# A change to a kernel

A Trainium2 kernel in Tile. Each change is traced through the code before it is run; then its result is given, and at the end why.

## The reference

~~~python
import numpy as np
import jax
import jax.numpy as jnp
def _softmax(x, axis=-1):
    return jax.nn.softmax(x, axis=axis)
def _gelu(x):
    return jax.nn.gelu(x, approximate=True)
def _silu(x):
    return jax.nn.silu(x)
def _sigmoid(x):
    return jax.nn.sigmoid(x)
def _layernorm(x, axis=-1, eps=1e-05):
    m = jnp.mean(x, axis=axis, keepdims=True)
    v = jnp.var(x, axis=axis, keepdims=True)
    return (x - m) / jnp.sqrt(v + eps)
def _scatter_add(tgt, idx, src, axis=0):
    return tgt.at[idx].add(src)
def _segment_sum(src, seg, n):
    return jax.ops.segment_sum(src, seg, n)
kernel_name = 'mk_gnn_preln_d2_gnn_r8_c01074'
def setup_inputs(seed: int=0):
    np.random.seed(seed)
    _w = jnp.asarray
    def _rec_inputs():
        import jax
        import jax.numpy as jnp
        _gk = jax.random.key(seed)
        x = -0.0005121 + 1.001 * jax.random.normal(jax.random.fold_in(_gk, 1), (12500, 64), jnp.float32)
        _s = jax.random.randint(jax.random.fold_in(_gk, 2), (100000,), 0, 12500, jnp.int32)
        _d = jax.random.randint(jax.random.fold_in(_gk, 3), (100000,), 0, 12500, jnp.int32)
        _loop = jnp.arange(12500, dtype=jnp.int32)
        src = jnp.concatenate([_s, _d, _loop])
        dst = jnp.concatenate([_d, _s, _loop])
        _o = jnp.argsort(dst, stable=True)
        src = src[_o]
        dst = dst[_o]
        edge_attr_8 = 0.000398945 + 1.00003 * jax.random.normal(jax.random.fold_in(_gk, 12), (212500, 8), jnp.float32)
        edge_type_16 = jax.random.randint(jax.random.fold_in(_gk, 14), (212500,), 0, 16, jnp.int32)
        return (x, src, dst, edge_attr_8, edge_type_16)
    x, src, dst, edge_attr_8, edge_type_16 = _rec_inputs()
    def _L0_gnn_setup():
        import jax, jax.numpy as jnp
        import numpy as np
        N_NODES = 6250
        N_EDGES = 100000
        D_IN = 64
        D_OUT = 64
        NUM_RELS = 16
        key = jax.random.key(seed)
        k1, k2, k3, k4, k5 = jax.random.split(key, 5)
        feat = jax.random.normal(k1, (N_NODES, D_IN), dtype=jnp.float32)
        weight = jax.random.normal(k2, (NUM_RELS, D_IN, D_OUT), dtype=jnp.float32) * 0.05
        src = jax.random.randint(k3, (N_EDGES,), 0, N_NODES, dtype=jnp.int32)
        dst = jax.random.randint(k4, (N_EDGES,), 0, N_NODES, dtype=jnp.int32)
        etypes = jax.random.randint(k5, (N_EDGES,), 0, NUM_RELS, dtype=jnp.int32)
        return {'feat': feat, 'weight': weight, 'src': src, 'dst': dst, 'etypes': etypes}
    _L0_gnn_all = _L0_gnn_setup()
    _L0_gnn_in = {k: v for k, v in _L0_gnn_all.items() if k in ('weight',)}
    del _L0_gnn_all
    def _L1_gnn_setup():
        import jax, jax.numpy as jnp
        import numpy as np
        N_NODES = 6250
        E_EDGES = 100000
        IN_F = 64
        OUT_F = 64
        EDGE_F = 8
        key = jax.random.key(seed)
        ks = jax.random.split(key, 6)
        x = jax.random.normal(ks[0], (N_NODES, IN_F), dtype=jnp.float32)
        edge_index = jax.random.randint(ks[1], (2, E_EDGES), 0, N_NODES, dtype=jnp.int64)
        edge_attr = jax.random.normal(ks[2], (E_EDGES, EDGE_F), dtype=jnp.float32)
        fan_in1 = 2 * IN_F + EDGE_F
        W1 = jax.random.normal(ks[3], (fan_in1, OUT_F), dtype=jnp.float32) / np.sqrt(fan_in1)
        b1 = jnp.zeros((OUT_F,), dtype=jnp.float32)
        W2 = jax.random.normal(ks[4], (OUT_F, OUT_F), dtype=jnp.float32) / np.sqrt(OUT_F)
        b2 = jnp.zeros((OUT_F,), dtype=jnp.float32)
        return {'x': x, 'edge_index': edge_index, 'edge_attr': edge_attr, 'W1': W1, 'b1': b1, 'W2': W2, 'b2': b2}
    _L1_gnn_all = _L1_gnn_setup()
    _L1_gnn_in = {k: v for k, v in _L1_gnn_all.items() if k in ('W1', 'b1', 'W2', 'b2')}
    del _L1_gnn_all
    return {'x': x, 'src': src, 'dst': dst, 'edge_attr_8': edge_attr_8, 'edge_type_16': edge_type_16, 'L0_gnn_weight': _L0_gnn_in['weight'], 'L1_gnn_W1': _L1_gnn_in['W1'], 'L1_gnn_b1': _L1_gnn_in['b1'], 'L1_gnn_W2': _L1_gnn_in['W2'], 'L1_gnn_b2': _L1_gnn_in['b2']}
def reference(x, src, dst, edge_attr_8, edge_type_16, L0_gnn_weight, L1_gnn_W1, L1_gnn_b1, L1_gnn_W2, L1_gnn_b2):
    import jax
    import jax.numpy as jnp
    def _L0_gnn_ref(feat, weight, src, dst, etypes):
        import jax, jax.numpy as jnp
        import numpy as np
        N_NODES = 6250
        N_EDGES = 100000
        D_IN = 64
        D_OUT = 64
        NUM_RELS = 16
        num_rels = weight.shape[0]
        h_src = feat[src]
        msg = jnp.zeros((h_src.shape[0], weight.shape[2]), dtype=feat.dtype)
        for r in range(num_rels):
            mask = etypes == r
            msg = msg + h_src * mask[:, None].astype(feat.dtype) @ weight[r]
        out = jax.ops.segment_sum(msg, dst, num_segments=feat.shape[0])
        return out
    def _L1_gnn_ref(x, edge_index, edge_attr, W1, b1, W2, b2):
        import jax, jax.numpy as jnp
        import numpy as np
        N_NODES = 6250
        E_EDGES = 100000
        IN_F = 64
        OUT_F = 64
        EDGE_F = 8
        src, dst = (edge_index[0], edge_index[1])
        msg_input = jnp.concatenate([x[src], x[dst], edge_attr], axis=1)
        h = jax.nn.relu(msg_input @ W1 + b1)
        msg = h @ W2 + b2
        out = jax.ops.segment_sum(msg, dst, num_segments=x.shape[0])
        return out
    edge_index = jnp.stack([src, dst])
    h = jnp.maximum(_layernorm(x, axis=-1), 0.0)
    x = x + _L0_gnn_ref(h, L0_gnn_weight, src, dst, edge_type_16)
    h = jnp.maximum(_layernorm(x, axis=-1), 0.0)
    x = x + _L1_gnn_ref(h, edge_index, edge_attr_8, L1_gnn_W1, L1_gnn_b1, L1_gnn_W2, L1_gnn_b2)
    return x
_drawn_inputs = setup_inputs
def setup_inputs(seed=0):
    import zlib
    import numpy as np
    out = dict(_drawn_inputs(seed))
    spreads = {'L1_gnn_b1': (0.0, 0.1), 'L1_gnn_b2': (0.0, 0.1)}
    factors = {}
    for name, (base, spread) in spreads.items():
        noise = np.random.default_rng([zlib.crc32(name.encode()), seed]).standard_normal(out[name].shape)
        drawn = base * np.exp(spread * noise) if base else spread * noise
        out[name] = jnp.asarray(drawn.astype(out[name].dtype))
    for name, factor in factors.items():
        out[name] = (out[name] * factor).astype(out[name].dtype)
    return out
~~~

## The kernel

This version passes the check below. Parts that the changes do not touch are left out, as marked.

~~~python
from contextlib import ExitStack, contextmanager
import numpy as np
import concourse.bacc as bacc
import concourse.bass as bass
import concourse.tile as tile
from concourse import mybir
from concourse._compat import with_exitstack
from concourse.bass_utils import run_bass_kernel_spmd
from concourse.masks import make_identity, make_upper_triangular
F32 = mybir.dt.float32
BF16 = mybir.dt.bfloat16
I32 = mybir.dt.int32
AF = mybir.ActivationFunctionType
ALU = mybir.AluOpType
AX = mybir.AxisListType
# ... lines 16 to 18 left out
P = 128
N = 12500
D = 64
R = 16
EA = 8
E = 212500
EPS = 1e-5
NB = -(-N // P)
LB = 14
# ... lines 28 to 32 left out
NT = 1664
EP = NT * P
PAD_DST = N
DA = D + 1
G = 4
W = 40
WT = 12
RW = R * WT
RH = R // 2
HW = RH * WT
AHEAD = 128
AHEAD2 = AHEAD + 28
NGR = NT // G
NTR = -(-E // P)
NTC = -(-(E - N) // P)
NGC = -(-NTC // G)
ROW = 208
# ... lines 50 to 55 stand in the diff
LROW = 416
LWIN = 672
LN = 32
LPARTS = EP // (P * LROW)
LOOPS_UPTO = [0, 2560, 5632, 8704, NB * P]
SRC = 1 << 14
MOVE = 1 << 19
# ... lines 63 to 73 stand in the diff
GS2 = 17
SLACK = 2
SN = BS * P
NFIN = NB // BS + 1
BLOCKS = [(BS * k, BS) for k in range(NFIN - 2)] + [(NB - 2, 1), (NB - 1, 1)]
# ... lines 79 to 92 stand in the diff
            most.append((x + ahead, ahead))
# ... lines 94 to 99 stand in the diff
        least.append((q * P * LROW, LOOPS_UPTO[q]))
# ... lines 101 to 107 stand in the diff
NG = NT // P
SB = 8
NS = -(-((EP + NB * (P - 1)) // P) // SB) * SB
NSB = NS // SB
CH = 17
assert NSB % CH == 0
JT = -(-NS // P)
REC = 4 + EA
def bc(ap, axis, n, shape):
# ... lines 117 to 123 stand in the diff
    keep = ctx.enter_context(tc.tile_pool(name="keep", bufs=1))
    dram = ctx.enter_context(tc.tile_pool(name="dram", bufs=1, space=DRAM))
    h_rows = dram.tile([NB * P, D], F32, name="h_rows")
    a_rows = dram.tile([NB * P, D], F32, name="a_rows")
    b_rows = dram.tile([NW, D], F32, name="b_rows")
    dst_l = dram.tile([NGR, G * P], BF16, name="dst_l")
    edges_c = dram.tile([EC * 2, 1], I32, name="edges_c")
    t_loop = dram.tile([NB * P, 1], F32, name="t_loop")
# ... lines 132 to 134 left out
    G_.iota(iota_n, pattern=[[1, P]], base=0, channel_multiplier=0, allow_small_or_imprecise_dtypes=True)
    eps = keep.tile([P, 1], F32, name="eps")
    V.memset(eps, EPS)
    x_sb = keep.tile([P, NB * D], F32, name="x_sb")
    x3 = x_sb.rearrange("p (b d) -> p b d", d=D)
    tail = N - (NB - 1) * P
    def load_x(b0, Q):
        full = min(b0 + LB, NB - 1)
        Q.dma_start(x3[:, b0:full, :], x[b0 * P : full * P].rearrange("(b p) d -> p b d", p=P))
        if b0 + LB == NB:
# ... lines 145 to 151 stand in the diff
    iota_s = keep.tile([P, RW], F32, name="iota_s")
    G_.iota(iota_s, pattern=[[1, RW]], base=0, channel_multiplier=0, allow_small_or_imprecise_dtypes=True)
    neg_w = keep.tile([W, 1], F32, name="neg_w")
    G_.iota(neg_w, pattern=[[0, 1]], base=0, channel_multiplier=-1, allow_small_or_imprecise_dtypes=True)
    def stats(pool, x_b, nb, name):
        st = pool.tile([P, nb, 6], F32, name=f"{name}_st")
        mv = pool.tile([P, nb, 2], F32, name=f"{name}_mv")
        rs = pool.tile([P, 2, nb], F32, name=f"{name}_rs")
        for k in range(nb):
            V.bn_stats(st[:, k, :], x_b[:, k, :])
        for k in range(nb):
            V.bn_aggr(mv[:, k, :], st[:, k, :])
        S.activation(rs[:, 0, :], mv[:, :, 1], AF.Sqrt, bias=eps, scale=1.0)
        V.reciprocal(rs[:, 1, :], rs[:, 0, :])
        return mv, rs[:, 1, :]
    def layer_norm(pool, b0, nb, name):
        shape = [P, nb, D]
        mv, rs = stats(pool, x3[:, b0 : b0 + nb, :], nb, name)
        h = pool.tile(shape, F32, name=f"{name}_h")
        V.tensor_tensor(h, x3[:, b0 : b0 + nb, :], bc(mv[:, :, 0], 2, D, shape), op=ALU.subtract)
        V.scalar_tensor_tensor(h, h, 0.0, bc(rs, 2, D, shape), op0=ALU.max, op1=ALU.mult)
# ... lines 173 to 186 left out
    def front(pool, xf):
        for k, nb in enumerate(FRONT):
            j0 = sum(FRONT[:k])
            x_b = xf[:, j0 : j0 + nb, :]
            mv, rs = stats(pool, x_b, nb, "r")
            off = pool.tile([P, nb], F32, name="r_off")
            last = V.scalar_tensor_tensor(off, mv[:, :, 0], -1.0, rs, op0=ALU.mult, op1=ALU.mult)
# ... lines 194 to 203 left out
    def in_order():
        with ExitStack() as c2:
            own = c2.enter_context(tc.tile_pool(name="own", bufs=1))
            land = c2.enter_context(tc.tile_pool(name="land", bufs=14))
            c3 = c2.enter_context(ExitStack())
            prep = c3.enter_context(tc.tile_pool(name="prep", bufs=2))
# ... lines 210 to 225 left out
            V_, S_, T_, Q_, P_ = (InOrder(e) for e in (V, S, T, nc.sync, G_))
            def load_rows(c, Q):
                firsts = first_of(rows_c[c], Q)
                w = prep.tile([P, 3, WIN + 1], I32, name="c_in")
                Q.dma_start(w, rows_c[c])
                return w, firsts
            def first_of(rows, Q):
                d = prep.tile([P // 2, 2], I32, name="r_first")
                Q.dma_start(d, rows[:, 0, :1].rearrange("(h p) o -> p (h o)", h=2))
# ... lines 235 to 240 stand in the diff
            src_c = own.tile([P, UPTO[-1]], I32, name="src_c")
            rsel = own.tile([P, RH], F32, name="rsel")
            G_.iota(rsel, pattern=[[2, RH]], base=0, channel_multiplier=0, allow_small_or_imprecise_dtypes=True)
            V.tensor_single_scalar(rsel[D:], rsel[D:], 1.0, op=ALU.add)
            place_c = own.tile([P // 2, PARTS, 2], F32, name="place_c")
            G_.iota(
                place_c,
                pattern=[[P * ROW, PARTS], [ROW, 2]],
                base=0,
                channel_multiplier=2 * ROW,
                allow_small_or_imprecise_dtypes=True,
# ... lines 252 to 276 stand in the diff
            for t in hid:
# ... lines 278 to 284 stand in the diff
            def weights_of_attributes():
                for t in b_win:
                    Q_.dma_start(t[W:, :], w1[2 * D :])
                    yield
            def local_targets():
                n = NGR // RB
                d = prep.tile([n, RB, G * P], I32, name="local_d", bufs=1)
                f = prep.tile([n, RB], I32, name="local_f", bufs=1)
                o = prep.tile([n, RB, G * P], BF16, name="local_o", bufs=1)
                Q_.dma_start(d, dst[:EP].rearrange("(n g e) -> n g e", n=n, g=RB))
                Q_.dma_start(f, first.rearrange("(n g) -> n g", n=n))
                yield from rest(8)
                for g in range(RB):
                    V_.tensor_tensor(o[:, g, :], d[:, g, :], f[:, g : g + 1].to_broadcast([n, G * P]), op=ALU.subtract)
                    yield
                Q_.dma_start(dst_l.rearrange("(n g) e -> n g e", n=n), o)
                Q_.dma_start(src_i, src_t)
# ... lines 302 to 323 left out
            def compact(c, rows, V, rest):
                d0 = prep.tile([P, 1], F32, name="c_d0")
                few = prep.tile([P, 1], F32, name="c_few")
                rows, firsts = rows
                at = prep.tile([P // 2, 2], F32, name="c_at")
                to = prep.tile([P // 2, 2], I32, name="c_to")
                f = prep.tile([P, 3, WIN + 1], F32, name="c_f", bufs=1)
                v = prep.tile([P, WIN], I32, name="c_v", bufs=1)
                move = prep.tile([P, WIN], I32, name="c_move", bufs=1)
                w = prep.tile([P, CL, 2], I32, name="c_out")
                dst_w, src_w, typ_w = rows[:, 0, :], rows[:, 1, :WIN], rows[:, 2, :WIN]
                past, m, word = f[:, 0, :], f[:, 1, :WIN], f[:, 2, :WIN]
                V.tensor_copy(d0, dst_w[:, :1])
                V.tensor_scalar(past, dst_w, d0, None, op0=ALU.subtract)
                yield
                V.tensor_tensor(m, past[:, 1:], past[:, :WIN], op=ALU.is_equal)
                V.tensor_tensor(m, m, past[:, :WIN], op=ALU.mult)
                yield
                V.tensor_scalar(word, typ_w, 1.0, 0.0, op0=ALU.add, op1=ALU.max)
                V.tensor_scalar(word, word, float(R + 1), float(SRC), op0=ALU.min, op1=ALU.mult)
                yield
                V.tensor_tensor(word, word, src_w, op=ALU.add)
                V.scalar_tensor_tensor(v, m, float(MOVE), word, op0=ALU.mult, op1=ALU.add)
                yield
                V.tensor_single_scalar(next(odds_of), past[:, WIN - 1 : WIN], float(WIN - 1 - CL), op=ALU.is_gt)
                V.tensor_single_scalar(few, past[:, ROW : ROW + 1], float(ROW - CL), op=ALU.is_lt)
                V.scalar_tensor_tensor(
                    next(odds_of), dst_w[:, ROW : ROW + 1], float(N), few, op0=ALU.is_lt, op1=ALU.mult
                )
                V.tensor_tensor(at, place_c[:, c, :], firsts, op=ALU.subtract)
                V.tensor_scalar(at, at, 0.0, float(EC - CL), op0=ALU.max, op1=ALU.min)
                V.tensor_single_scalar(to, at, 2.0, op=ALU.mult)
                yield
                for k in range(5):
                    n = 1 << k
                    V.tensor_single_scalar(move, v, MOVE << k, op=ALU.bitwise_and)
                    V.copy_predicated(v[:, : WIN - n], move[:, n:], v[:, n:])
                    yield
                V.tensor_single_scalar(w[:, :, 0], v[:, :CL], MOVE - 1, op=ALU.bitwise_and)
                V.tensor_single_scalar(move[:, :CL], v[:, :CL], 19, op=ALU.logical_shift_right)
                yield
                V.tensor_scalar(w[:, :, 1], move[:, :CL], d0, None, op0=ALU.add)
                yield from rest(8)
                yield from store(edges_c, to, w.rearrange("p c k -> p (c k)"), rest)
            def store(table, to, rows, rest, pause=16):
                for half in range(2):
                    P_.indirect_dma_start(
                        out=table[:, :],
                        out_offset=bass.IndirectOffsetOnAxis(ap=to[:, half : half + 1], axis=0),
                        in_=rows[half * P // 2 : (half + 1) * P // 2],
# ... lines 374 to 379 stand in the diff
                return w, first_of(rows_l[q], Q_)
            def loops(q, rows, pauses=(8, 16)):
                d0 = prep.tile([P, 1], F32, name="l_d0")
                few = prep.tile([P, 1], F32, name="l_few")
                rows, firsts = rows
                to = prep.tile([P // 2, 2], I32, name="l_to")
                f = prep.tile([P, 4, LWIN + 1], F32, name="l_f", bufs=1)
                top = prep.tile([P, LN], F32, name="l_top")
                top_i = prep.tile([P, LN], I32, name="l_top_i")
# ... lines 389 to 391 left out
                V_.tensor_scalar(past, dst_w, d0, None, op0=ALU.subtract)
                yield
                V_.tensor_tensor(ends, past[:, 1:], past[:, :LWIN], op=ALU.subtract)
                yield
                V_.tensor_scalar(typ, typ_w, 1.0, 0.0, op0=ALU.add, op1=ALU.max)
# ... lines 397 to 432 left out
            def load_tiles(c, Q):
                b0, b1 = UPTO[c], UPTO[c + 1]
                n = b1 - b0
                q = prep.tile([PMAX // 2, 2, P, 2], I32, name="t_in")
                row = prep.tile([1, 2, PMAX], I32, name="t_row")
                words = edges_c[2 * P * b0 : 2 * P * b1, :]
                Q.dma_start(q[: n // 2], words.rearrange("(r i e w) o -> r i e (w o)", i=2, e=P, w=2))
                Q.dma_start(row[:, 0, :n], words.rearrange("(t x) o -> o t x", x=2 * P)[:, :, 1])
                Q.dma_start(row[:, 1, :n], step_c[b0:b1].unsqueeze(0))
                return q, row
            def codes(c, q, row, psA, V, S, T, rest):
                b0, nt = UPTO[c], UPTO[c + 1] - UPTO[c]
                n = nt // 2
                i_ = prep.tile([PMAX // 2, 3, 2, P], I32, name="t_i", bufs=1)
                f = prep.tile([PMAX // 2, 3, 2, P], F32, name="t_f", bufs=1)
                most = prep.tile([PMAX // 2, 1], F32, name="t_most")
                code = prep.tile([P, PMAX], F32, name="code")
# ... lines 450 to 455 stand in the diff
                V.tensor_single_scalar(rel, word, 14, op=ALU.logical_shift_right)
                yield
                V.tensor_single_scalar(sf, low, float(N - 1), op=ALU.min)
                V.tensor_single_scalar(even, rel, 1, op=ALU.bitwise_and)
                yield
                V.tensor_tensor(d, q[:n, :, :, 1], bc(first_d, 2, P, [n, 2, P]), op=ALU.subtract)
                V.tensor_tensor(most[:n], d[:, 0, P - 1 :], d[:, 1, P - 1 :], op=ALU.max)
                V.tensor_single_scalar(next(odds_of)[:n], most[:n], float(WT), op=ALU.is_ge)
                yield
                V.scalar_tensor_tensor(d, rel, float(WT // 2), d, op0=ALU.mult, op1=ALU.add)
                V.scalar_tensor_tensor(d, even, -float(HW - WT // 2), d, op0=ALU.mult, op1=ALU.add)
                yield
# ... lines 468 to 473 stand in the diff
                V.tensor_tensor(places[:, :nt], row[:, 0, :nt], row[:, 1, :nt], op=ALU.subtract)
                V.tensor_scalar(
                    places[:, :nt], places[:, :nt], 0.0, float(SN + AHEAD - WT), op0=ALU.max, op1=ALU.min
                )
                yield from rest(2)
                yield from take(bank)
                turned = psA.tile([P, 2, 2, PMAX // 2], F32, name="hT", bufs=1)
                for k, t in enumerate((sf, d)):
# ... lines 482 to 485 left out
                V.tensor_copy(src_c[:, b0 : b0 + nt].rearrange("p (r i) -> p i r", i=2), turned[:, 0, :, :n])
# ... lines 487 to 494 left out
            def gather(table, idx, g, last):
                t = land.tile([P, G, D], F32, name="rows")
                tiles = [i for i in range(G) if g * G + i < last]
                for i in tiles:
                    k = g * G + i
                    P_.indirect_dma_start(
                        out=t[:, i, :],
                        out_offset=None,
                        in_=table,
                        in_offset=bass.IndirectOffsetOnAxis(ap=idx[:, k : k + 1], axis=0),
                    )
                return t, len(tiles)
            def relations(code, k, n):
                off = wk.tile([P, G, RW], BF16, name="off_r")
                oh = wk.tile([P, G, RW], F32, name="oh_r", bufs=L1_PE[0] + 2)
                for i in range(n):
                    S_.activation(off[:, i, :], iota_s, AF.Abs, bias=code[:, k + i : k + i + 1])
                S_.activation(oh[:, :n, :], off[:, :n, :], AF.Relu, bias=1.0, scale=-1.0)
                return oh
            def windows(row, k, top, engine, n=RG):
                with behind(engine.engine):
                    _, vals = nc.values_load_multi_w_load_instructions(
                        row[0:1, k : k + n],
                        engines=(engine.engine.engine,),
                        min_val=0,
                        max_val=top,
                        skip_runtime_bounds_check_because="no less than 0, and no more than the last place",
                    )
                return vals
# ... lines 524 to 526 left out
            def finish(k, psA):
# ... lines 528 to 547 left out
                st = wk.tile([P, nb, 6], F32, name="s_st")
                mv = wk.tile([P, nb, 2], F32, name="s_mv")
                rs = wk.tile([P, 2, nb], F32, name="s_rs")
# ... lines 551 to 589 left out
            codes_of = {}
# ... lines 591 to 594 left out
            def some(t, at, b0, n, psA):
# ... lines 596 to 600 left out
                rel = prep.tile([P, BS * P], F32, name="b_rel", bufs=3)
# ... lines 602 to 628 left out
            def verdict(psA):
                span = prep.tile([NGR // G, 2, G], I32, name="v_span", bufs=1)
                bad = prep.tile([NGR // G, G], F32, name="v_bad", bufs=1)
# ... lines 632 to 641 left out
                V_.scalar_tensor_tensor(
                    bad, span[:, 1, :], -float(W), span[:, 0, :], op0=ALU.add, op1=ALU.is_ge,
                    accum_out=next(odds_of)[: NGR // G],
                )
                for k, (n, op) in enumerate(((len(LEAST), ALU.is_lt), (len(MOST), ALU.is_gt))):
                    V_.scalar_tensor_tensor(
                        bad_l[:, :n], lim[:, k, 0, :n], 0.0, lim[:, k, 1, :n], op0=ALU.add, op1=op,
                        accum_out=next(odds_of)[:1],
# ... lines 650 to 659 left out
            def chain(*parts):
                for part in parts:
                    yield from part
            def prepare(c, psA):
                rows = load_rows(c, Q_)
                yield from rest(6)
                yield from compact(c, rows, V_, rest)
                yield from rest(16)
                q, row = load_tiles(c, Q_)
                yield from rest(10)
                yield from codes(c, q, row, psA, V_, S_, T_, rest)
            def more_loops(q):
                rows = load_loops(q)
# ... lines 673 to 678 stand in the diff
                    yield from more_loops(c // 2 + 1)
                if c == 1:
                    yield from local_targets()
                    yield from weights_of_attributes()
                yield from locals_of(c)
                if c + 1 == PARTS:
                    yield from verdict(psA)
            def first_layer(psA, loops_0):
                first_loops = loops(0, loops_0, (12, 4))
                for _ in range(16):
                    next(first_loops)
# ... lines 690 to 701 stand in the diff
                            pa_of[g][half * D : (half + 1) * D, i, :],
                            lhsT=rows_of[g][:, i, :],
                            rhs=oh_of[g][:, i, half * HW : (half + 1) * HW],
                            start=True,
                            stop=True,
                        )
# ... lines 708 to 740 stand in the diff
                                next(part)
                        if it == BEGIN - 1:
                            for _ in chain(*first_begin):
                                pass
                    now, adds = of_pe.get(it, []), of_add.get(it, [])
                    for g in now:
                        pa_of[g] = psA.tile([P, G, HW], F32, name="pa", bufs=4)
                    for j in range(max(len(now), len(adds))):
                        for i in range(G):
                            if j < len(now) and i < n_of[now[j]]:
# ... lines 751 to 754 left out
                            add(a, i)
                            for _ in range(1 if a <= FIN1[NREG - 1] else 2 if a <= FIN1[NFIN - 2] else 3):
                                next(open_step, None)
                            next(fresh, None)
# ... lines 759 to 794 left out
            def second_layer(ps):
# ... lines 796 to 798 left out
                a_of, n_of, oh_of, pz_of, hid_of, pa_of = {}, {}, {}, {}, {}, {}
                at, at_b = {}, {}
                of_z, of_hid, of_pe, of_add = (turns(lag, NGR) for lag in (L2_Z, L2_HID, L2_PE, L2_ADD))
                for it in range(NGR + L2_ADD[1]):
# ... lines 803 to 834 left out
                    for g in of_hid.get(it, []):
                        n = n_of[g]
                        if n:
# ... lines 838 to 840 left out
                            oh_of[g] = wk2.tile([P, G, W], F32, name="oh", bufs=5)
# ... lines 842 to 856 left out
                    next(open_step, None)
                    for g in of_add.get(it, []):
                        if n_of[g]:
                            if g % RG == 0:
                                at.update(enumerate(windows(place_row, g, SN + AHEAD2 - W, V_), g))
                            to = sums[STEP[g] % 2][:, bass.ds(at.pop(g), W)]
                            V_.tensor_tensor(to, to, pa_of.pop(g), op=ALU.add)
                        if g in FIN:
                            k = FIN.index(g)
                            for _ in open_step:
                                pass
                            if k + 1 < NFIN:
                                n = BLOCKS[k][1] * P
                                V_.tensor_copy(sums[(k + 1) % 2][:, :AHEAD2], sums[k % 2][:, n : n + AHEAD2])
                            open_step = results(k, ps)
                for _ in open_step:
                    pass
            with tc.tile_pool(name="own_ps1", bufs=1, space=PSUM) as psA:
# ... lines 875 to 882 stand in the diff
                for _ in codes(0, q, row, psA, V, S, T, lambda n: ()):
                    pass
                loops_0 = load_loops(0)
                for last_front in h_of:
                    pass
                last_ins[V] = last_front
                c4.close()
                wk = c3.enter_context(tc.tile_pool(name="first_wk", bufs=2))
                first_layer(psA, loops_0)
            c3.close()
            wk2 = c2.enter_context(tc.tile_pool(name="second_wk", bufs=2))
            last_ins.clear()
            with tc.tile_pool(name="own_ps2", bufs=1, space=PSUM) as psB:
                second_layer(psB)
    def in_any_order():
        for b0 in range(0, NB, XB):
            load_x(b0, nc.sync)
        with ExitStack() as c0:
# ... lines 901 to 905 left out
            early = c0.enter_context(tc.tile_pool(name="early", bufs=1))
            blk_row = early.tile([1, 2, P * JT], I32, name="blk_row")
            with ExitStack() as c1:
                big = c1.enter_context(tc.tile_pool(name="p1big", bufs=1))
                wk = c1.enter_context(tc.tile_pool(name="p1wk", bufs=2))
# ... lines 911 to 921 left out
                wrel = big.tile([D, R, D], F32, name="wrel")
# ... lines 923 to 936 left out
                ok = big.tile([P, NT], F32, name="ok")
# ... lines 938 to 952 left out
                OB = 16
# ... lines 954 to 1001 left out
                LB = 14
# ... lines 1003 to 1025 left out
                CB = 13
                n_batches = NT // OB
                for q in range(n_batches):
                    t0 = q * OB
                    if q % CB == 0:
                        cs = slice(t0, t0 + CB * OB)
                        at = wk.tile([P, CB * OB, EA], F32, name="at")
# ... lines 1033 to 1105 left out
            def gather(pool, table, rc, j0, col):
                t = pool.tile([P, SB, D], F32, name="rows_of", bufs=4)
                for i in range(SB):
                    G_.indirect_dma_start(
                        out=t[:, i, :],
                        out_offset=None,
                        in_=table,
                        in_offset=bass.IndirectOffsetOnAxis(ap=rc[:, j0 + i, col : col + 1], axis=0),
                    )
                return t
            def block_offsets(sb, k, engine):
                w = (D, DA)[k]
                _, vals = nc.values_load_multi_w_load_instructions(
# ... lines 1119 to 1125 left out
            with ExitStack() as c2:
                wk = c2.enter_context(tc.tile_pool(name="p2wk", bufs=2))
# ... lines 1128 to 1141 left out
            late = c0.enter_context(tc.tile_pool(name="late", bufs=1))
# ... lines 1143 to 1145 left out
            w1ab = late.tile([D, 2, D], F32, name="w1ab")
# ... lines 1147 to 1151 left out
            b1_bc = late.tile([P, D], F32, name="b1_bc")
            nc.scalar.dma_start(b1_bc, b1.unsqueeze(0).to_broadcast([P, D]))
            w2b = late.tile([DA, D], F32, name="w2b")
            nc.scalar.dma_start(w2b[:D, :], w2)
            nc.scalar.dma_start(w2b[D:DA, :], b2.unsqueeze(0))
            with ExitStack() as c3:
                wk = c3.enter_context(tc.tile_pool(name="p3wk", bufs=2))
                ps = c3.enter_context(tc.tile_pool(name="p3ps", bufs=2, space=PSUM))
                LB = 14
# ... lines 1161 to 1186 left out
            with ExitStack() as c4:
                wk = c4.enter_context(tc.tile_pool(name="p4wk", bufs=2))
# ... lines 1189 to 1228 left out
            with ExitStack() as c5:
                wk = c5.enter_context(tc.tile_pool(name="p5wk", bufs=3))
                ps = c5.enter_context(tc.tile_pool(name="p5ps", bufs=2, space=PSUM))
                LB = 7
                for b0 in range(0, NB, LB):
                    po = ps.tile([P, LB, D], F32, name="po")
                    for b in range(LB):
                        at = (b0 + b) * DA
# ... lines 1237 to 1250 left out
    bad = nc.values_load(flag[0:1, 0:1], min_val=0, max_val=1 << 20, skip_runtime_bounds_check_because="a count")
    with tc.If(bad > 0):
        in_any_order()
def kernel(x, src, dst, edge_attr_8, edge_type_16, L0_gnn_weight, L1_gnn_W1, L1_gnn_b1, L1_gnn_W2, L1_gnn_b2):
# ... lines 1255 to 1259 left out
    def by_tile(a):
        return np.ascontiguousarray(a.reshape(NT, P).T)
    dst_p = padded(dst, PAD_DST, EP + 2 * LROW)
    src_p, typ_p, attr_p = padded(src, 0, len(dst_p)), padded(edge_type_16, -1, len(dst_p)), padded(edge_attr_8, 0)
    def rows(parts, row, width):
        order = np.arange(parts * P).reshape(parts, P // 2, 2).transpose(0, 2, 1).reshape(-1)
        at = order[:, None] * row + np.arange(width + 1)
# ... lines 1267 to 1269 left out
    def limits(of):
        at, limit = np.array(of, np.int32).T
        return np.stack([dst_p[at], limit.astype(dst_p.dtype)])
    first = dst_p[: EP : G * P]
    last = first.copy()
    last[: E // (G * P)] = dst_p[G * P - 1 : E : G * P]
    last[E // (G * P)] = dst_p[E - 1]
    arrays = {
        "x": np.ascontiguousarray(x),
        "src": src_p[:EP],
        "dst": dst_p,
        "etype": typ_p[:EP],
        "attr": attr_p,
        "src_t": by_tile(src_p[:EP]),
        "dst_t": by_tile(dst_p[:EP]),
        "attr_t": np.ascontiguousarray(attr_p.T),
        "first": np.ascontiguousarray(first),
# ... lines 1287 to 1292 stand in the diff
        "step_c": np.repeat(np.array([BLOCKS[k][0] * P for k in STEP1], np.int32), G),
        "w_rel": np.ascontiguousarray(L0_gnn_weight),
        "w1": np.ascontiguousarray(L1_gnn_W1),
        "b1": np.ascontiguousarray(L1_gnn_b1),
        "w2": np.ascontiguousarray(L1_gnn_W2),
        "b2": np.ascontiguousarray(L1_gnn_b2),
    }
    nc = bacc.Bacc("TRN2", target_bir_lowering=False, num_devices=1)
    aps = {
        name: nc.dram_tensor(f"in_{name}", a.shape, mybir.dt.from_np(a.dtype), kind="ExternalInput").ap()
        for name, a in arrays.items()
    }
    out = nc.dram_tensor("out_0", (N, D), F32, kind="ExternalOutput").ap()
# ... lines 1306 to 1309 left out
~~~

## The check

Each version is built for the chip and then run in the instruction-level simulator with its race detector on. The run must end, and the outputs must be finite and agree with the reference within bounds. A version can fail by a data race, a semaphore race, a deadlock, NaN or inf, wrong values, a read of memory that it has not written, or a refusal by the build. The simulator fills memory that was never written with NaN and refuses most reads of bytes that still belong to an earlier tile. Tile gives a tile its slot at its first write; tiles of one tag take their slots in the order in which the code first writes them, while other ready work may be reordered; a deadlock over slots is found when the kernel is built.

## Change 1, to the kernel above

~~~diff
--- before.py
+++ after.py
@@ -50,6 +50,12 @@
 WIN = 224
 CL = 202
 PARTS = EP // (P * ROW)
+RAWG = 8
+RAWT = RAWG * G
+RAWE = RAWT * P
+CUT = 28
+SHIFT = RAWG - CUT // G
+NG1 = NGC + SHIFT
 UPTO = [0, 188, 384, 580, 776, 972, 1168, 1364, 2 * -(-NTC // 2)]
 PMAX = max(b - a for a, b in zip(UPTO, UPTO[1:]))
 EC = EP - N + P * 8 // 5 + 7
@@ -63,11 +69,11 @@
 L1_PE, L1_ADD = (2, 1), (5, 2)
 L2_Z, L2_HID, L2_PE, L2_ADD = (3, 1), (4, 1), (6, 1), (9, 1)
 BEGIN = 8
-def turns(lag, n, early=lambda g: 0):
+def turns(lag, n, early=lambda g: 0, before=0):
     most, least = lag
     of = {}
     for g in range(n):
-        of.setdefault(max(early(g), g + max(least, min(most, most - (g - (n - 40)) // 4))), []).append(g)
+        of.setdefault(max(early(g), g - before + max(least, min(most, most - (g - (n - 40)) // 4))), []).append(g)
     return of
 NW = NB * P + W
 BS = 2
@@ -79,14 +85,14 @@
 NREG = NFIN - 3
 FIN = [-(-GS2 * (k + 1) // 2) + SLACK - 1 for k in range(NREG)] + [408, 412, NGR - 1]
 STEP = [sum(f < g for f in FIN) for g in range(NGR)]
-FIN1 = [8 * (k + 1) + SLACK - 1 for k in range(NREG)] + [384, 388, NGC - 1]
-STEP1 = [sum(f < g for f in FIN1) for g in range(NGC)]
+FIN1 = [8 * (k + 1) + SLACK - 1 + SHIFT for k in range(NREG)] + [384 + SHIFT, 388 + SHIFT, NG1 - 1]
+STEP1 = [sum(f < g for f in FIN1) for g in range(NG1)]
 def bounds():
     least, most = [(0, 0)], [(0, 0)]
     for k in range(NFIN - 1):
         b0, nb = BLOCKS[k]
         end = (b0 + nb) * P
-        x = (FIN1[k] + 1) * G * P
+        x = (FIN1[k] + 1 - SHIFT) * G * P
         least.append((x + end, end))
         ahead = end + AHEAD - WT
         if x + ahead < E:
@@ -94,6 +100,8 @@
         x = (FIN[k] + 1) * G * P
         least.append((x, end))
         most.append((min(x, E) - 1, end + AHEAD2 - W))
+    most.append((RAWE, RAWE - CUT * P))
+    most.append((RAWE - 1, SN + AHEAD - WT))
     for c in range(1, PARTS):
         most.append((c * P * ROW, c * P * ROW - UPTO[c] * P))
     for q in range(1, LPARTS):
@@ -101,7 +109,7 @@
     return least, most
 LEAST, MOST = bounds()
 WE = W + EA
-NBW = 10
+NBW = 8
 RG = 8
 RB = 4
 NCH = 8
@@ -117,7 +125,7 @@
     return ap.unsqueeze(axis).to_broadcast(shape)
 @with_exitstack
 def gnn_kernel(
-    ctx: ExitStack, tc, x, src, dst, etype, attr, src_t, dst_t, attr_t, rows_c, rows_l, first, last, step_t, step_c, least, most, w_rel, w1, b1, w2, b2, out
+    ctx: ExitStack, tc, x, src, dst, etype, attr, src_t, dst_t, attr_t, rows_c, rows_l, raw_c, raw_f, first, last, step_t, step_c, least, most, w_rel, w1, b1, w2, b2, out
 ):
     nc = tc.nc
     V, S, G_, T = nc.vector, nc.scalar, nc.gpsimd, nc.tensor
@@ -145,7 +153,7 @@
             V.memset(x3[:, NB - 1, :], 0.0)
             Q.dma_start(x3[:tail, NB - 1, :], x[(NB - 1) * P :])
     flag = keep.tile([1, 1], I32, name="flag")
-    NCK = 3 * PARTS + 4 * LPARTS + 3
+    NCK = 3 * PARTS + 4 * LPARTS + 4
     odds = keep.tile([P, NCK], F32, name="odds")
     V.memset(odds, 0.0)
     odds_of = iter([odds[:, k : k + 1] for k in range(NCK)])
@@ -235,6 +243,20 @@
                 return d
             c4 = c3.enter_context(ExitStack())
             fr = c4.enter_context(tc.tile_pool(name="front", bufs=2))
+            raw = own.tile([P, 4, RAWT], I32, name="raw")
+            nc.sync.dma_start(raw, raw_c)
+            raw_rows = [own.tile([P, 2, G, D], F32, name=f"raw_rows{k}") for k in range(RAWG // 2)]
+            raw_tiles = iter(range(RAWT))
+            def gather_raw(n):
+                for _, k in zip(range(n), raw_tiles):
+                    g, i = divmod(k, G)
+                    P_.indirect_dma_start(
+                        out=raw_rows[g // 2][:, g % 2, i, :],
+                        out_offset=None,
+                        in_=x[:, :],
+                        in_offset=bass.IndirectOffsetOnAxis(ap=raw[:, 3, k : k + 1], axis=0),
+                    )
+                return ()
             rows_0 = load_rows(0, nc.sync)
             xf = load_front(fr)
             tables = [own.tile([P, RH, SN + AHEAD], F32, name=f"table{k}") for k in range(2)]
@@ -252,25 +274,15 @@
             )
             none = own.tile([1, NB * P - N], F32, name="none")
             G_.memset(none, -1.0)
-            G_.dma_start(t_loop[N:, :].rearrange("n o -> o n"), none)
             wrel = own.tile([P, RH, D], F32, name="wrel")
-            for k in range(2):
-                G_.dma_start(wrel[k * D : (k + 1) * D], w_rel[k::2].rearrange("r i o -> i r o"))
             local = own.tile([P, NT], F32, name="local")
             sums = [own.tile([DA, SN + AHEAD2], F32, name=f"sums{k}") for k in range(2)]
             first_row = own.tile([1, NGR], I32, name="first_row")
-            G_.dma_start(first_row, first.unsqueeze(0))
             src_i = own.tile([P, NT], I32, name="src_i")
             place_row = own.tile([1, NGR], I32, name="place_row")
-            G_.dma_start(place_row, step_t[::G].unsqueeze(0))
             w1ab = own.tile([P, 2, D], F32, name="w1ab")
-            for k in range(2):
-                G_.dma_start(w1ab[k * D : (k + 1) * D], w1[: 2 * D].rearrange("(k i) o -> i k o", k=2))
             b1_bc = own.tile([P, D], F32, name="b1_bc")
-            G_.dma_start(b1_bc, b1.unsqueeze(0).to_broadcast([P, D]))
             w2b = own.tile([DA, D], F32, name="w2b")
-            G_.dma_start(w2b[:D, :], w2)
-            G_.dma_start(w2b[D:DA, :], b2.unsqueeze(0))
             b_win = [own.tile([WE, D], F32, name=f"b_win{k}") for k in range(NBW)]
             NHID = 6
             hid = [own.tile([P, G, DA], F32, name=f"hid{k}") for k in range(NHID)]
@@ -278,7 +290,22 @@
                 G_.memset(t[:, :, D:], 1.0)
             zero = own.tile([W, D], F32, name="zero")
             G_.memset(zero, 0.0)
-            G_.dma_start(b_rows[NB * P :, :], zero)
+            def weights():
+                for k in range(2):
+                    Q_.dma_start(wrel[k * D : (k + 1) * D], w_rel[k::2].rearrange("r i o -> i r o"))
+                    Q_.dma_start(w1ab[k * D : (k + 1) * D], w1[: 2 * D].rearrange("(k i) o -> i k o", k=2))
+                    yield
+                Q_.dma_start(b1_bc, b1.unsqueeze(0).to_broadcast([P, D]))
+                Q_.dma_start(t_loop[N:, :].rearrange("n o -> o n"), none)
+                yield
+                Q_.dma_start(first_row, first.unsqueeze(0))
+                Q_.dma_start(place_row, step_t[::G].unsqueeze(0))
+                yield
+                Q_.dma_start(w2b[:D, :], w2)
+                Q_.dma_start(w2b[D:DA, :], b2.unsqueeze(0))
+                yield
+                Q_.dma_start(b_rows[NB * P :, :], zero)
+                yield
             def rest(n):
                 for _ in range(n):
                     yield
@@ -374,6 +401,54 @@
                         in_offset=None,
                     )
                     yield from rest(pause)
+            raw_code = own.tile([P, RAWT], F32, name="raw_code")
+            raw_places = own.tile([1, RAWT], I32, name="raw_places")
+            def codes_raw():
+                f = prep.tile([P, RAWT], I32, name="raw_f", bufs=1)
+                row = prep.tile([1, RAWT], I32, name="raw_r", bufs=1)
+                even = prep.tile([P, RAWT], I32, name="raw_e", bufs=1)
+                rel = prep.tile([P, RAWT], I32, name="raw_t", bufs=1)
+                d = prep.tile([P, RAWT], F32, name="raw_d", bufs=1)
+                ok = prep.tile([P, RAWT], F32, name="raw_ok", bufs=1)
+                bad = prep.tile([P, RAWT], F32, name="raw_bad", bufs=1)
+                Q_.dma_start(f, raw_f.unsqueeze(0).to_broadcast([P, RAWT]))
+                Q_.dma_start(row, raw_f.unsqueeze(0))
+                dst_r, next_r, typ_r = raw[:, 0], raw[:, 1], raw[:, 2]
+                V_.tensor_scalar(rel, typ_r, 1.0, 0.0, op0=ALU.add, op1=ALU.max)
+                V_.tensor_single_scalar(rel, rel, float(R + 1), op=ALU.min)
+                V_.tensor_single_scalar(even, rel, 1, op=ALU.bitwise_and)
+                yield
+                V_.tensor_tensor(ok, dst_r, next_r, op=ALU.is_equal)
+                V_.scalar_tensor_tensor(ok, rel, 1.0, ok, op0=ALU.is_ge, op1=ALU.mult)
+                V_.scalar_tensor_tensor(ok, rel, float(R), ok, op0=ALU.is_le, op1=ALU.mult)
+                yield
+                V_.tensor_tensor(d, dst_r, f, op=ALU.subtract)
+                V_.scalar_tensor_tensor(bad, d, float(WT), d, op0=ALU.is_ge, op1=ALU.mult, accum_out=next(odds_of))
+                V_.scalar_tensor_tensor(d, rel, float(WT // 2), d, op0=ALU.mult, op1=ALU.add)
+                yield
+                V_.scalar_tensor_tensor(d, even, -float(HW - WT // 2), d, op0=ALU.mult, op1=ALU.add)
+                V_.scalar_tensor_tensor(d, d, float(1 + HW - WT), ok, op0=ALU.add, op1=ALU.mult)
+                V_.tensor_scalar(raw_code, d, -1.0, 1.0, op0=ALU.mult, op1=ALU.add)
+                yield
+                V_.tensor_scalar(raw_places, row, 0.0, float(SN + AHEAD - WT), op0=ALU.max, op1=ALU.min)
+                yield
+            def rows_raw(k):
+                n = 2 * G
+                r = raw_rows[k].rearrange("p a g d -> p (a g) d")
+                st = prep.tile([P, n, 6], F32, name="raw_st")
+                mv = prep.tile([P, n, 2], F32, name="raw_mv")
+                rs = prep.tile([P, 3, n], F32, name="raw_rs")
+                for i in range(n):
+                    V_.bn_stats(st[:, i, :], r[:, i, :])
+                for i in range(n):
+                    V_.bn_aggr(mv[:, i, :], st[:, i, :])
+                S_.activation(rs[:, 0, :], mv[:, :, 1], AF.Sqrt, bias=eps, scale=1.0)
+                yield
+                V_.reciprocal(rs[:, 1, :], rs[:, 0, :])
+                V_.scalar_tensor_tensor(rs[:, 2, :], mv[:, :, 0], -1.0, rs[:, 1, :], op0=ALU.mult, op1=ALU.mult)
+                for i in range(n):
+                    S_.activation(r[:, i, :], r[:, i, :], AF.Relu, bias=rs[:, 2, i : i + 1], scale=rs[:, 1, i : i + 1])
+                yield
             def load_loops(q):
                 w = prep.tile([P, 3, LWIN + 1], I32, name="l_in", bufs=1)
                 Q_.dma_start(w, rows_l[q])
@@ -450,6 +525,10 @@
                 places = prep.tile([1, PMAX], I32, name="places")
                 codes_of[c] = code, places
                 word, first_d = q[:n, :, :, 0], q[:n, :, 0, 1]
+                if c == 0:
+                    place_w = prep.tile([PMAX // 2, 2, P], F32, name="t_place", bufs=1)[:n]
+                    G_.iota(place_w, pattern=[[P, 2], [1, P]], base=0, channel_multiplier=2 * P, allow_small_or_imprecise_dtypes=True)
+                    V.tensor_tensor(place_w, place_w, q[:n, :, :, 1], op=ALU.add)
                 low, rel, even = (i_[:n, k] for k in range(3))
                 sf, d, ok = (f[:n, k] for k in range(3))
                 V.tensor_single_scalar(low, word, SRC - 1, op=ALU.bitwise_and)
@@ -468,6 +547,8 @@
                 V.tensor_single_scalar(ok, rel, 1.0, op=ALU.is_ge)
                 V.scalar_tensor_tensor(ok, rel, float(R), ok, op0=ALU.is_le, op1=ALU.mult)
                 yield
+                if c == 0:
+                    V.scalar_tensor_tensor(ok, place_w, float(RAWE), ok, op0=ALU.is_ge, op1=ALU.mult)
                 V.scalar_tensor_tensor(d, d, float(1 + HW - WT), ok, op0=ALU.add, op1=ALU.mult)
                 V.tensor_scalar(d, d, -1.0, 1.0, op0=ALU.mult, op1=ALU.add)
                 yield
@@ -673,6 +754,8 @@
                 yield from rest(8)
                 yield from loops(q, rows)
             def beside_part(c, psA):
+                if c == 0:
+                    yield from weights()
                 if c + 1 < PARTS:
                     yield from prepare(c + 1, psA)
                 if c % 2 == 0 and c < 6:
@@ -690,12 +773,18 @@
                 first_begin = []
                 open_step, coming, fresh = iter(()), iter(()), iter(())
                 n_of, oh_of, rows_of, pa_of = {}, {}, {}, {}
-                of_pe = turns(L1_PE, NGC, lambda g: BEGIN + 1 + g // 2)
-                of_add = turns(L1_ADD, NGC, lambda g: BEGIN + 2 + g // 2)
-                of_oh = turns((0, 0), NGC, lambda g: BEGIN + g // 2 if g < 2 * BEGIN else 0)
+                of_pe = turns(L1_PE, NG1, lambda g: BEGIN + 1 + g // 2, RAWG)
+                of_add = turns(L1_ADD, NG1, lambda g: BEGIN + 2 + g // 2, RAWG)
+                of_oh = turns((0, 0), NG1, lambda g: BEGIN + g // 2, RAWG)
+                for g in range(RAWG):
+                    rows_of[g], n_of[g] = raw_rows[g // 2][:, g % 2], G
+                more = chain(codes_raw(), *(rows_raw(k) for k in range(RAWG // 2)))
                 def part_of(g):
-                    c = sum(g * G >= b for b in UPTO[1:])
-                    return c, g * G - UPTO[c]
+                    if g < RAWG:
+                        return (raw_code, raw_places), g * G, RAWT
+                    k = (g - SHIFT) * G
+                    c = sum(k >= b for b in UPTO[1:])
+                    return codes_of[c], k - UPTO[c], UPTO[c + 1] - UPTO[c]
                 def products(g, i):
                     for half in range(2):
                         T_.matmul(
@@ -708,33 +797,38 @@
                 def add(a, i):
                     k = a * G + i
                     if i < n_of[a]:
-                        ca, ka = part_of(a)
+                        of, ka, n = part_of(a)
                         ka += i
-                        if ka % RG == 0:
-                            n = min(RG, UPTO[ca + 1] - UPTO[ca] - ka)
-                            at.update(enumerate(windows(codes_of[ca][1], ka, SN + AHEAD - WT, V_, n), k))
+                        if k not in at:
+                            n = min(RG - ka % RG, n - ka)
+                            at.update(enumerate(windows(of[1], ka, SN + AHEAD - WT, V_, n), k))
                         to = tables[STEP1[a] % 2][:, :, bass.ds(at.pop(k), WT)]
                         V_.tensor_tensor(to, to, pa_of[a][:, i, :].rearrange("p (r n) -> p r n", r=RH), op=ALU.add)
                 at = {}
-                for it in range(NGC + L1_ADD[1]):
-                    g = it
-                    if g < NGC:
-                        c, kc = part_of(g)
-                        if kc == 0:
+                for it in range(NG1 - RAWG + L1_ADD[1]):
+                    g = it + RAWG
+                    if g < NG1:
+                        k = (g - SHIFT) * G
+                        if it == 0 or k in UPTO:
+                            c = sum(k >= b for b in UPTO[1:])
                             for _ in coming:
                                 next(fresh, None)
                             coming = beside_part(c, psA)
-                        if g % 56 == 16 and g // 56 < NB // LB:
-                            load_x(g // 56 * LB, Q_)
-                        rows_of[g], n_of[g] = gather(h_rows[:, :], src_c, g, NTC)
+                        if it % 56 == 4 and it // 56 < NB // LB:
+                            load_x(it // 56 * LB, Q_)
+                        rows_of[g], n_of[g] = gather(h_rows[:, :], src_c, g - SHIFT, NTC)
                     for g in of_oh.get(it, []):
-                        c, kc = part_of(g)
-                        oh_of[g] = relations(codes_of[c][0], kc, n_of[g])
+                        of, k, _ = part_of(g)
+                        oh_of[g] = relations(of[0], k, n_of[g])
                     if it < BEGIN:
                         for _ in range(G):
                             next(first_loops, None)
+                        for _ in range(2):
+                            next(more, None)
                         if it == BEGIN - 2:
                             for _ in first_loops:
+                                pass
+                            for _ in more:
                                 pass
                             first_begin = [begin(0, psA), some(tables[0], SN, BS, 1, psA), begin(1, psA)]
                             for part in first_begin:
@@ -875,8 +969,10 @@
                 h_of = front(fr, xf)
                 for _ in range(2):
                     next(h_of)
-                for _ in compact(0, rows_0, V, lambda n: ()):
+                gather_raw(9)
+                for _ in compact(0, rows_0, V, lambda n: gather_raw(4) if n > 8 else ()):
                     pass
+                gather_raw(RAWT)
                 q, row = load_tiles(0, nc.sync)
                 for _ in range(3):
                     next(h_of)
@@ -1287,6 +1383,10 @@
         "last": last,
         "rows_c": rows(PARTS, ROW, WIN),
         "rows_l": rows(LPARTS, LROW, LWIN),
+        "raw_c": np.ascontiguousarray(
+            np.stack([by_tile(a)[:, :RAWT] for a in (dst_p[:EP], dst_p[1 : EP + 1], typ_p[:EP], src_p[:EP])], 1)
+        ),
+        "raw_f": np.ascontiguousarray(dst_p[:RAWE:P]),
         "least": limits(LEAST),
         "most": limits(MOST),
         "step_t": np.repeat(np.array([BLOCKS[k][0] * P for k in STEP], np.int32), G),
~~~

### Trace

1. The diff, hunk by hunk.
- Constants: RAWG=8, RAWT=32, RAWE=4096, CUT=28, SHIFT=8-7=1, NG1=NGC+1.
- `turns` gains `before`, which brings each turn forward.
- FIN1 and STEP1 move by SHIFT; `bounds` subtracts SHIFT and gains two MOST entries.
- NBW goes from 10 to 8, and NCK gains one column of `odds`.
- `raw`, `raw_rows0..3` and `gather_raw` are new (SBUF, indirect loads from `x`).
- Weight loads leave `G_` for `weights()` on `Q_`, stepped from `beside_part(0)`.
- `codes_raw` and `rows_raw` are new, with tags raw_f, raw_r, raw_e, raw_t, raw_d, raw_ok, raw_bad, raw_st, raw_mv, raw_rs.
- `codes` masks edges of part 0 with `place_w`.
- The `first_layer` schedules, `part_of`, `add` and the main loop renumber groups.
- Start-up calls `gather_raw`; the host adds `raw_c` and `raw_f`.

2. Numbering. Groups 0..7 are raw tiles. For g>=8, `k = (g - SHIFT) * G`, so g=8 takes compact tile 28=CUT, g=9 takes tile 32, and the last, NG1-1, takes compact group NGC-1. Does skipping tiles 0..27 lose an edge? The edge at position 4096 has compact place 4096-dst; `most.append((RAWE, RAWE - CUT * P))` bounds that dst by 512, so the place is at least 3584=28*128. None is lost. Overlap is masked: place plus dst is the original position, and `float(RAWE), ok, op0=ALU.is_ge` drops those below 4096. The iota `[[P, 2], [1, P]]` with multiplier 2*P matches the "(r i e w)" load.

3. Raw codes. `by_tile(a)[:, :RAWT]` stacked on axis 1 gives [128,4,32], matching `raw`; plane 3 is src, as `raw[:, 3, k : k + 1]` reads. Equality of dst with the next dst drops the self-loop that ends each run, as `compact` does. The code arithmetic repeats `codes`: d, then rel*6, then the even correction, then times ok, negated, plus 1. The span check takes the one extra `odds` column that NCK adds. Places are raw first dst with no base; FIN1[0]=8+1+1=10, so STEP1[0..7]=0 and base 0 is right.

4. Are the raw values ready? `codes_raw` yields six times and four `rows_raw` twice each, 14 steps; two steps in each of it=0..6, then `for _ in more` at it=6, finish them. The first one-hot is at `BEGIN + g // 2`=8. The rows are gathered for all 32 tiles by `gather_raw(9)`, the calls from `compact`'s rests and `gather_raw(RAWT)`, before `first_layer`.

5. Slots at the schedule's joins. `land` has 14: g=8 is gathered at it=0 and read by PE at 9+4=13, when g=21 takes the fourteenth slot; at it=14 the first is free. `oh_r` has L1_PE[0]+2=4: at it=13, groups 8..11 are live, exactly four. `pa` has 4: at it=23, PE takes 28 and 29, with 26 due at 23 and 27 at 24; four tiles. At it=24, 27..30 are live, four again. In the steady state PE is at g-6 and addition at g-3, also four. The last addition is at NG1-1-8+2 or earlier, inside `range(NG1 - RAWG + L1_ADD[1])`. No slot cycle appears in the printed tags.

6. Window reads in `add`. For a raw group the row has 32 entries; ka=0,8,16,24 start batches of 8. For g=8, ka=28: `RG - ka % RG`=4, so four values are loaded, and g=9 at ka=32 starts a full batch. The keys k=a*G+i agree between filling and `at.pop(k)`. This closes.

7. What base do those compact windows subtract? `load_tiles` still does `Q.dma_start(row[:, 1, :n], step_c[b0:b1].unsqueeze(0))`, indexed by compact tile. The host still builds `"step_c": np.repeat(np.array([BLOCKS[k][0] * P for k in STEP1], np.int32), G)`, whose index is now group number including the raw groups. Compact tile t belongs to g=t//4+1, but step_c[t] comes from STEP1[t//4]. The table written is `tables[STEP1[a] % 2]` with a=t//4+1. So one group of lag stands between base and table.

8. First trip across a boundary. For g=8, 9, 10, both STEP1[g] and STEP1[g-1] are 0. For g=11, STEP1[11]=1 because FIN1[0]=10<11, so tables[1] is the target with base 256. Its compact tiles are 40..43, and step_c[40..43] is BLOCKS[STEP1[10]]=0. With about 16 edges per node left after loops, tile 40's first dst is near 40*128/16=320. Its place should be near 64; it is 320. The clamp is SN+AHEAD-WT=256+128-12=372, so it stays in bounds and finite: sums for node 320 are added in the column of node 576.

9. A middle trip and a guard. FIN1[1]=18: g=19 uses tables[0] with base 512, while step_c[72] gives 256. The same slip recurs at every change of STEP1, one group of 512 edges each, including the last blocks. Could `verdict` send the run to `in_any_order`? LEAST and MOST compare dst at chosen positions against true block limits, with `(FIN1[k] + 1 - SHIFT)` giving the old positions; the span checks use first dst, not step_c. Nothing printed compares the computed place. With the guard quiet, the wrong sums go to the output.

10. Remaining places. `weights()` now fills `wrel` and others from the background chain; how many steps run before the first use of `wrel` lies in left-out lines, so no finding rests there. `b_win` shrinks to 8 and its users are not printed in full. The total SBUF cannot be formed. The new vector operands are SBUF; `accum_out` goes to a [P,1] column.

11. Weighing. The masking, schedule and raw codes close. The base lag is certain on every schedule: one group after each block change has its relation sums placed one block width, usually 256 columns, too far. Windows stay clamped inside 384 columns, so neither NaN nor an out-of-bounds access follows from it. About fifty groups of 512 edges, a sizeable share of messages, land on wrong nodes, which the comparison should catch. The forecast is finite wrong values.

Verdict before the run: it gives wrong values (chance of passing: 4 in 100).

### Result

The version gave wrong values.

~~~text
output 0 (12500, 64): relative error 2.070e-01 (under 2e-2 is asked for); farthest at (591, 20): -49.98486328125 for -19.758930206298828
~~~

## Trying a fix

Step 7 found this fault, and step 9 its second trip. Row 591 of the message lies near group 19's first node, about 72*128/16 = 576; `step_c` gives that group 256 where `tables[0]` starts at 512. Compact group j needs the base of `STEP1[j + SHIFT]`, supplied once on the host.

~~~diff
--- before.py
+++ after.py
@@ -1391,5 +1391,5 @@
         "most": limits(MOST),
         "step_t": np.repeat(np.array([BLOCKS[k][0] * P for k in STEP], np.int32), G),
-        "step_c": np.repeat(np.array([BLOCKS[k][0] * P for k in STEP1], np.int32), G),
+        "step_c": np.repeat(np.array([BLOCKS[k][0] * P for k in STEP1[SHIFT:]], np.int32), G),
         "w_rel": np.ascontiguousarray(L0_gnn_weight),
         "w1": np.ascontiguousarray(L1_gnn_W1),
~~~

Entry t of the row becomes the base of group t//4+1, the group whose `STEP1` picks the table. The array keeps NG1 - SHIFT = NGC groups of G entries, enough for every `step_c[b0:b1]`. Raw groups do not read it and have base 0. The printed bounds already subtract SHIFT. The remaining risk is a second numbering slip in the left-out lines of the first layer, or an ordering fault hidden by the value error; neither shows in the printed code. Chance of passing: 91 in 100.

The patched version passed the check.

The pass confirms that the one host line was the fault, and no second one showed, in the left-out lines or elsewhere; the patched version was not run on a chip. The patch cures the fault: windows now subtract the base of the table they are added to. It adds no ordering and gives up no part of the change. No other printed place needs mending.

## Why change 1 failed

The deciding rule comes from the code: a place is first dst minus the base of the table it is added to, so both must be taken from the same group. Before the change, compact tile t belonged to group t//4 on both sides, and one `STEP1` served host and kernel. Plain arithmetic is wrong, so a chip running the same program would be wrong too (not run).

The trace in hindsight. Steps 7 to 9 decided it. Step 4 is false in its count: "`codes_raw` yields six times" and "14 steps". It yields five times, and four `rows_raw` yield twice each, 13 in all; two a turn over it=0 to 6 still cover them. `STEP1` changes 49 times, which fits "About fifty". Step 9's quiet `verdict` rested partly on left-out lines; the wrong output fits it. Step 10 left the first use of `wrel` and the users of `b_win` open; the patched version, which differs only in `step_c`, settles both for the simulator.

To carry over. When a change renumbers a schedule, here by inserting items at its front, check every table derived from that schedule, host arrays included, for whether its reader indexes by the old or the new number.
